# A change to a kernel

A Trainium2 kernel in raw Bass. Each change is traced through the code before it is run; then its result is given, and at the end why.

## The inputs

From the reference program:

~~~python
kernel_name = 'mk_xattn_ffn_d1_seqx_r4_dc12c7'
~~~

The reference program's inputs, by name, type and shape:

~~~text
x: float32 [16, 256, 512]
ctx_2048: float32 [16, 256, 512]
L0_xattn_Wq: float32 [512, 2048]
L0_xattn_Wk: float32 [512, 2048]
L0_xattn_Wv: float32 [512, 2048]
L0_xattn_Wo: float32 [2048, 512]
L0_ffn_w_gate: float32 [2048, 512]
L0_ffn_w_up: float32 [2048, 512]
L0_ffn_w_down: float32 [512, 2048]
~~~

## The kernel

This version passes the check below. Parts that the changes do not touch are left out, as marked.

~~~python
import numpy as np
import concourse.bass as bass
from concourse import mybir
from contextlib import ExitStack
F32 = mybir.dt.float32
F16 = mybir.dt.float16
BF16 = mybir.dt.bfloat16
FP8 = mybir.dt.float8e4
I32 = mybir.dt.int32
ALU = mybir.AluOpType
ACT = mybir.ActivationFunctionType
AX_X = mybir.AxisListType.X
P = 128
B, S, D, H, HD, I = 16, 256, 512, 16, 128, 2048
BLOCK = 32
NBLK = D // BLOCK
KC = D // P
QUAD = 4
NQ = B * H // QUAD
QPB = H // QUAD
ROWS = S // QPB
TILES = B * S // P
CHUNKS = I // 512
FFN_TILES = 48
FFN_FROM, FFN_TO = QPB, QPB + FFN_TILES
PAIRS = 2 * TILES
WCHUNK = 8192
PIECE = 1024
PIECES = WCHUNK // PIECE
SLOTS = 4
EARLY = PIECES - QUAD
QK_AT, V_AT, O_AT = (0, 3, 4, 7), (1, 5), (2, 6)
X_SCALE, W_SCALE, V_SCALE, P_SCALE, C_SCALE = 8.0, 128.0, 8.0, 4096.0, 16.0
QK_OUT = HD ** -0.25 / (X_SCALE * W_SCALE)
V_OUT = V_SCALE / (X_SCALE * W_SCALE)
C_OUT = C_SCALE / (P_SCALE * V_SCALE)
O_OUT = 1.0 / (C_SCALE * W_SCALE)
EXP_MASK = 0x7F800000
TINY = 2.0 ** -100
PARTS = ((0, 0), (0, 1), (1, 0))
def build(nc, xq, kvt, wattn, wffn, xtok, out):
    xqs = nc.dram_tensor("x_scratch", (TILES, P, D), BF16, kind="Internal").ap()
    wqs = nc.dram_tensor("ffn_scratch", (FFN_TILES, P, 4 * P), BF16, kind="Internal").ap()
    ctx = ExitStack()
    with ctx:
        def sb(name, cols, dt, rows=P):
            return ctx.enter_context(nc.sbuf_tensor(name, [rows, cols], dt))
        def bank(name):
            return ctx.enter_context(nc.psum_tensor(name, [P, 512], F32))
        def sem(name):
            return ctx.enter_context(nc.semaphore(name))
        wall = sb("attn_weights", QPB * 2 * WCHUNK, F16)
        xT = sb("xT", 2 * 2 * KC * 2 * P, F16)
        kvT = sb("kvT", 2 * 2 * KC * 2 * P, F16)
        qk = sb("qk", 2 * 512, F16)
        prob = sb("prob", 512, F32)
        psplit = sb("psplit", 2 * 2 * 2 * 256, F16)
        probT = sb("probT", 2 * 512, F16)
        vbuf = sb("vbuf", 2 * 2 * 2 * 256, F16)
        cbuf = sb("cbuf", QUAD * 2 * 256, F16)
        acc = sb("acc", 2 * 2 * D, F32)
# ... lines 62 to 71 left out
        rsum = sb("rsum", 2, F32)
        rrec = sb("rrec", 2, F32)
        wsrc = sb("ffn_w", 512, F32)
        wy = sb("ffn_y", 512, F32)
# ... lines 76 to 98 left out
        def carve(cols, dt=F32):
            at = places[0]
            places[0] += cols * mybir.dt.size(dt) // 4
            assert places[0] <= WCHUNK
            t = space[:, at:places[0]]
            return t if dt == F32 else t.bitcast(dt)
        sil = carve(2 * 512)
        inter = carve(4 * 512)
# ... lines 107 to 113 left out
        FW = 2 * 2 * WCHUNK
        fw = wall[:, FW:FW + FFN_TILES * 512].bitcast(BF16)
        bS, bQK, bC, bV, bPT, bO, bX, bW = [bank(n) for n in
                                            ("b_s", "b_qk", "b_c", "b_v", "b_pt", "b_o", "b_x", "b_w")]
        pW = bPT[:, 0:256].bitcast(BF16)
        o_bank = [bO, bW]
        gate = [bPT, bQK]
        up = [bX, bV]
        first_bank = [bX, bW]
        names = """waited ident_ready zeroed first_x_loaded first_kv_loaded
            first_stats first_aggr first_step first_rstd first_xn first_tr first_hi first_kv_hi first_lo
            stage_loaded0 stage_loaded1 stage_loaded2 stage_loaded3 piece_hi piece_lo_even piece_lo_odd
            x_loaded kv_loaded stats_done aggr_done rstd_step rstd_done xn_ready x_tr x_hi x_lo kv_hi kv_lo
            s_done max_done exp_done sum_scaled rec_done
            qk_done qk_hi qk_lo c_done c_hi c_lo v_done v_hi v_lo p_hi p_lo pt_loaded o_done o_added
            acc_loaded x1_stored
            ffn_loaded ffn_amax ffn_pow ffn_scale ffn_inv ffn_y ffn_exp ffn_magic ffn_add ffn_sub ffn_clip ffn_q
            ffn_tr ffn_moved ffn_stored gate_up_resident down_resident
            t_stats t_aggr t_step t_rstd t_xn x_amax_done x_pow_done x_scale_done x_inv_done x_round x_clip x_q
            xq_stored xqT_loaded0 xqT_loaded1
            gu_done silu_done inner_done i_amax_done i_pow_done i_inv_done i_scale_done i_round_a i_round_b i_clip i_q
            iqT_loaded0 iqT_loaded1 iqT_loaded2 iqT_loaded3 down_done d_moved out_stored0 out_stored1"""
        sm = {n: sem(n) for n in names.split()}
        sm["first_loaded"] = [sem(f"first_loaded{pc}") for pc in range(PIECES)]
        block = ctx.enter_context(nc.Block())
        def wait_apart(eng, name, value):
            eng.wait_ge(sm[name], value)
            eng.sem_inc(sm["waited"], 1)
        def par_tile(buf, n):
            return buf[:, bass.ds((n & 4) * 512, 2048)].rearrange("p (t c h f) -> p t c h f", t=2, c=KC, h=2)
        def prep_slot(buf, m, part):
            v = buf[:, :].rearrange("p (u c h z f) -> p u z h c f", u=4, c=KC, h=2, z=2)
            return v[:, bass.ds((m >> 1) & 3, 1), bass.ds(m & 1, 1), part, :, :].rearrange("p u z c f -> p (u z c) f")
        def attn_w(n, part, off, size):
            return wall[:, bass.ds((n & 3) * (2 * WCHUNK) + part * WCHUNK + off, size)]
        def piece(chunk, pc, part):
            return wall[:, bass.ds(chunk * (2 * WCHUNK) + part * WCHUNK + pc * PIECE, PIECE)]
        def wait_split(eng, chunk, pc):
            eng.wait_ge(sm["piece_lo_odd" if pc % 2 else "piece_lo_even"], chunk * (PIECES // 2) + pc // 2 + 1)
        def staged(chunk, pc):
            if isinstance(chunk, int) and chunk == 0:
                return first_stage[:, pc * PIECE:(pc + 1) * PIECE]
            return stages[pc % SLOTS]
        def first_slot(buf, tile_, part):
            return buf[:, tile_ * 1024:(tile_ + 1) * 1024].rearrange("p (c h f) -> p h c f", c=KC, h=2)[:, part]
        def first_kv(m):
            return first_kv_rows[:, m * KC * ROWS:(m + 1) * KC * ROWS].rearrange("p (c f) -> p c f", c=KC)
        def half(buf, part, size=512):
            return buf[:, part * size:(part + 1) * size]
        def by_block(t):
            return t.rearrange("p (b e) -> p b e", e=BLOCK)
        def spread(t):
            return t[:, :, None].to_broadcast([P, t.shape[1], BLOCK])
        def p_part(k, q, part):
            at = (k % 2) * 1024 + q * 512 + part * 256
            return psplit[:, at:at + 256]
        @block.sync
        def _(eng):
            def load_piece(g, slot):
                eng.dma_start(stages[slot],
                              wattn[bass.ds(g, 1), :, :].rearrange("g p f -> p (g f)")
                              ).then_inc(sm[f"stage_loaded{slot}"], 16)
# ... lines 176 to 183 left out
            def transpose_p(i, half_):
                wait_apart(eng, "p_lo", i + 1)
                wait_apart(eng, "c_done", i + 1)
                eng.dma_start_transpose(probT[:, :].rearrange("p (j f) -> p j f", j=8),
                                        half(psplit, half_, 1024)).then_inc(sm["pt_loaded"], 16)
            def reload(g):
                eng.wait_ge(sm["piece_lo_odd" if g % 2 else "piece_lo_even"], g // 2 + 1)
                load_piece(g + SLOTS, g % SLOTS)
            def load_ffn(w):
                eng.dma_start(wsrc[:, :], wffn[bass.ds(w, 1), :, :].rearrange("g p f -> p (g f)")
                              ).then_inc(sm["ffn_loaded"], 16)
            def store_ffn(w):
                eng.wait_ge(sm["ffn_moved"], w + 1)
                eng.dma_start(wqs[bass.ds(w, 1), :, :].rearrange("g p f -> p (g f)"), wt[:, :]
                              ).then_inc(sm["ffn_stored"], 16)
            def ffn_quad(n, store=True, load=True):
                for k in range(QUAD):
                    transpose_p(4 * n + k, k % 2)
                    if store and k == 0:
                        store_ffn(n - FFN_FROM - 1)
                    if load and k == 1:
                        w = n - FFN_FROM
                        eng.wait_ge(sm["ffn_y"], w + 1)
                        load_ffn(w + 1)
# ... lines 208 to 223 left out
            def load_x_tile(t, at):
                if not isinstance(t, int) or t >= 2:
                    wait_apart(eng, "gu_done", 4 * (t - 1))
                wait_apart(eng, "xq_stored", 16 * (t + 1))
                eng.dma_start_transpose(half(xqT, at).rearrange("p (c f) -> p c f", c=KC),
                                        xqs[bass.ds(t, 1), :, :].rearrange("g p f -> p (g f)")
                                        ).then_inc(sm[f"xqT_loaded{at}"], 16)
            def transpose_inner(v, at):
                wait_apart(eng, "i_q", v + 1)
                if not isinstance(v, int) or v >= 4:
                    wait_apart(eng, "down_done", v - 3)
                eng.dma_start_transpose(half(iqT, at, 1024).rearrange("p (j f) -> p j f", j=8),
                                        half(iq, at % 2, 1024)).then_inc(sm[f"iqT_loaded{at}"], 16)
            def tile(t, at, more=True):
                if more:
                    load_x_tile(t + 1, 1 - at)
                for h in range(2):
                    transpose_inner(2 * t + h, 2 * at + h)
# ... lines 242 to 251 left out
        def _(eng):
# ... lines 253 to 262 left out
            def load_x(r):
                eng.dma_start(xrow[:, :], xq[bass.ds((r + QPB) & (NQ - 1), 1), :, :].rearrange("g p f -> p (g f)")
                              ).then_inc(sm["x_loaded"], 16)
            def load_kv(r):
                eng.dma_start(kvrow[:, :], kvt[bass.ds((r + QPB) & (NQ - 1), 1), :, :].rearrange("g p f -> p (g f)")
                              ).then_inc(sm["kv_loaded"], 16)
            def rstd(rows, width, aggr, step, done, m):
                def then(ins, k):
                    ins.then_inc(sm[step], 1)
                    wait_apart(eng, step, 5 * m + k)
# ... lines 273 to 282 left out
            def split_piece(chunk, pc):
                wait_apart(eng, "piece_hi", chunk * PIECES + pc + 1)
                eng.tensor_tensor(piece(chunk, pc, 1), staged(chunk, pc), piece(chunk, pc, 0), ALU.subtract
                                  ).then_inc(sm["piece_lo_odd"], 1)
            def prep(r):
                rstd(ROWS, 1, "aggr_done", "rstd_step", "rstd_done", r)
                wait_apart(eng, "xn_ready", r + 1)
                load_x(r + 1)
                split = 0 if not isinstance(r, int) or r >= QPB else QUAD // 2 if r == QPB - 1 else QUAD
                for k in range(QUAD):
                    if k == 2:
                        wait_apart(eng, "kv_lo", r + 1)
                        load_kv(r + 1)
                    if k < split:
                        g = EARLY + 2 * k + 1
                        split_piece(r + g // PIECES, g % PIECES)
            def round_ffn(w):
                eng.wait_ge(sm["ffn_magic"], w + 1)
                eng.tensor_tensor(wr, wy[:, :], wc, ALU.add).then_inc(sm["ffn_add"], 1)
                eng.wait_ge(sm["ffn_add"], w + 1)
                eng.tensor_tensor(wr, wr, wc, ALU.subtract).then_inc(sm["ffn_sub"], 1)
                wait_apart(eng, "ffn_sub", w + 1)
                eng.tensor_scalar(wr, wr, 6.0, -6.0, ALU.min, ALU.max).then_inc(sm["ffn_clip"], 1)
                eng.wait_ge(sm["ffn_clip"], w + 1)
                eng.wait_ge(sm["ffn_tr"], w)
                eng.tensor_tensor(by_block(wb[:, :]), by_block(wr), spread(ws), ALU.mult).then_inc(sm["ffn_q"], 1)
            def tile_rstd(b):
                def then(ins, k):
                    ins.then_inc(sm["t_step"], 1)
                    wait_apart(eng, "t_step", 5 * b + k)
# ... lines 313 to 321 left out
            def x_round(t, j):
                wait_apart(eng, "x_inv_done", t + 1)
                if not isinstance(t, int) or t > 0:
                    wait_apart(eng, "x_clip", t)
                eng.tensor_tensor(by_block(x8), by_block(half(xn, j)), spread(x_inv), ALU.mult, saturate=False
                                  ).then_inc(sm["x_round"], 1)
            def x_rescale(t):
                wait_apart(eng, "x_clip", t + 1)
                wait_apart(eng, "x_scale_done", t + 1)
                eng.tensor_tensor(by_block(xq_b), by_block(xq_b), spread(x_scale), ALU.mult).then_inc(sm["x_q"], 1)
                wait_apart(eng, "x_q", t + 1)
                eng.dma_start(xqs[bass.ds(t, 1), :, :].rearrange("g p f -> p (g f)"), xq_b
                              ).then_inc(sm["xq_stored"], 16)
            def store_x1(b, slot):
                wait_apart(eng, "o_added", 2 * (b + 1))
                eng.dma_start(out[bass.ds(2 * b, 2), :, :].rearrange("t p d -> p t d"), slot
                              ).then_inc(sm["x1_stored"], 16)
            def batch(s, ffn=False, more=True, prepare=True):
                slot = acc[:, bass.ds((s & 1) * 2 * D, 2 * D)].rearrange("p (t d) -> p t d", t=2)
                first_s = isinstance(s, int) and s == 0
# ... lines 342 to 375 left out
            with eng.Fori(13, 15) as s:
                batch(s)
            batch(B - 1, more=False, prepare=False)
            x_rescale(2 * B - 3)
            store_x1(B - 1, acc[:, 0:2 * D].rearrange("p (t d) -> p t d", t=2))
            def round_b(v, h):
                wait_apart(eng, "i_inv_done", v + 1)
                if not isinstance(v, int) or v >= 2:
                    wait_apart(eng, "i_clip", v - 1)
                eng.tensor_tensor(by_block(half(i8, 2 * h + 1)), by_block(half(inter, 2 * h + 1)),
                                  spread(i_inv[:, NBLK:2 * NBLK]), ALU.mult, saturate=False
                                  ).then_inc(sm["i_round_b"], 1)
            def rescale(v, h):
                wait_apart(eng, "i_clip", v + 1)
                wait_apart(eng, "i_scale_done", v + 1)
                q = half(iq, h, 1024)
                eng.tensor_tensor(by_block(q), by_block(q), spread(i_scale), ALU.mult).then_inc(sm["i_q"], 1)
            def add_out(t, at):
                wait_apart(eng, "d_moved", t + 1)
                eng.dma_start(out[bass.ds(t, 1), :, :].rearrange("g p f -> p (g f)"), half(dsum, at),
                              accum_op=ALU.add).then_inc(sm[f"out_stored{at}"], 16)
# ... lines 397 to 427 left out
        def _(eng):
            def hi(dst, src, scale, ready, value, done):
                eng.wait_ge(sm[ready], value)
                eng.activation(dst, src, ACT.Copy, scale=scale).then_inc(sm[done], 1)
            def split_piece(chunk, pc):
                if isinstance(chunk, int) and chunk == 0:
                    eng.wait_ge(sm["first_loaded"][pc], 16)
                else:
                    eng.wait_ge(sm[f"stage_loaded{pc % SLOTS}"],
                                16 * ((chunk - 1) * (PIECES // SLOTS) + pc // SLOTS + 1))
                last = eng.activation(piece(chunk, pc, 0), staged(chunk, pc), ACT.Copy, scale=W_SCALE)
                if pc % 2:
                    last = eng.activation(staged(chunk, pc), staged(chunk, pc), ACT.Copy, scale=W_SCALE)
                last.then_inc(sm["piece_hi"], 1)
            def x_prep(m):
                hi(prep_slot(xT, m + QPB, 0), bX[:, 0:KC * ROWS].rearrange("p (c f) -> p c f", c=KC), X_SCALE,
                   "x_tr", m + 1, "x_hi")
            def kv_prep(m):
                hi(prep_slot(kvT, m + QPB, 0), kvrow[:, :].rearrange("p (c f) -> p c f", c=KC), X_SCALE,
                   "kv_loaded", 16 * (m + 1), "kv_hi")
            def quad(n, front=True, split=0, ffn=False, prepare=True):
                for k in range(QUAD):
                    i = 4 * n + k
                    if front or k == 0:
                        eng.wait_ge(sm["max_done"], i + 1)
                        eng.wait_ge(sm["p_lo"], i)
                        for q in range(2):
                            last = eng.activation(half(prob, q, 256), half(bS, q, 256), ACT.Exp,
                                                  bias=nmax[:, q:q + 1], scale=1.0, accum_out=rsum[:, q:q + 1])
                        last.then_inc(sm["exp_done"], 1)
                        if not isinstance(n, int) or i >= 2:
                            eng.wait_ge(sm["pt_loaded"], 16 * (i - 1))
                        eng.wait_ge(sm["rec_done"], i + 1)
                        for q in range(2):
                            last = eng.activation(p_part(k, q, 0), half(prob, q, 256), ACT.Copy, scale=rrec[:, q:q + 1])
                        last.then_inc(sm["p_hi"], 1)
                    if front:
                        hi(half(qk, 0), bQK[:, :], QK_OUT, "qk_done", i + 1, "qk_hi")
                    if front or k < 2:
                        hi(half(cbuf, 2 * ((k + 2) % 4), 256), bC[:, 0:256], C_OUT, "c_done", i + 1, "c_hi")
                    if front:
                        hi(half(vbuf, 2 * k, 256), bV[:, 0:256], V_OUT, "v_done", i + 1, "v_hi")
                    if prepare and k == 1:
                        kv_prep(n)
                    if prepare and k == 2:
                        x_prep(n)
                    if ffn and k == 0:
                        w = n - FFN_FROM - 1
                        eng.wait_ge(sm["ffn_tr"], w + 1)
                        if not isinstance(w, int) or w > 0:
                            eng.wait_ge(sm["ffn_stored"], 16 * w)
                        eng.activation(wt[:, :], pW, ACT.Copy).then_inc(sm["ffn_moved"], 1)
                    if isinstance(n, int) and n == NQ and k == 0:
                        eng.preload_act_table(ACT.Silu)
                        silu(0, 0)
                        silu(0, 1)
                    if k < split:
                        for g in (EARLY + 2 * k, EARLY + 2 * k + 1):
                            split_piece(n + g // PIECES, g % PIECES)
            def load_resident(w0, w1, quads, done):
                eng.wait_ge(sm["v_done"], 4 * quads)
                eng.wait_ge(sm["o_done"], 4 * quads)
                eng.dma_start(fw[:, w0 * 512:w1 * 512].rearrange("p (w f) -> p w f", w=w1 - w0),
                              wqs[w0:w1].rearrange("w p f -> p w f")).then_inc(sm[done], 16)
            def silu(t, k):
                u = 4 * t + k
                eng.wait_ge(sm["gu_done"], u + 1)
                if not isinstance(t, int) or u >= 2:
                    eng.wait_ge(sm["inner_done"], u - 1)
                eng.activation(half(sil, k % 2), gate[k % 2][:, :], ACT.Silu).then_inc(sm["silu_done"], 1)
            eng.preload_act_table(ACT.Exp)
            split_piece(0, 0)
            for m in range(QPB):
                hi(prep_slot(kvT, m, 0), first_kv(m), X_SCALE, "first_kv_loaded", 16, "first_kv_hi")
            split_piece(0, 1)
            for tile_ in range(2):
                hi(first_slot(xT, tile_, 0), first_bank[tile_][:, :].rearrange("p (c f) -> p c f", c=KC), X_SCALE,
                   "first_tr", tile_ + 1, "first_hi")
            for pc in range(2, EARLY):
# ... lines 507 to 511 left out
            quad(FFN_FROM)
            quad(FFN_FROM + 1, ffn=True)
            with eng.Fori(FFN_FROM + 2, FFN_TO + 1) as n:
                quad(n, ffn=True)
            with eng.Fori(FFN_TO + 1, NQ - 4) as n:
                quad(n)
            for n in range(NQ - 4, NQ - 1):
                quad(n, prepare=False)
            eng.wait_ge(sm["ffn_stored"], 16 * FFN_TILES)
            load_resident(0, 32, NQ - 1, "gate_up_resident")
            quad(NQ - 1, prepare=False)
            load_resident(32, FFN_TILES, NQ, "down_resident")
            quad(NQ, front=False, prepare=False)
            def move_down(t, at):
                eng.wait_ge(sm["down_done"], 2 * t + 2)
                if not isinstance(t, int) or t >= 2:
                    eng.wait_ge(sm[f"out_stored{at}"], 8 * (t - at))
                eng.activation(half(dsum, at), o_bank[at][:, :], ACT.Copy).then_inc(sm["d_moved"], 1)
            def scale(v):
                eng.wait_ge(sm["i_pow_done"], v + 1)
                if not isinstance(v, int) or v > 0:
                    eng.wait_ge(sm["i_q"], v)
                eng.activation(i_scale, i_pow, ACT.Copy, scale=16.0).then_inc(sm["i_scale_done"], 1)
            def tile(t, at, begun=0, out_=True):
                for h in range(2):
                    for k in (2 * h, 2 * h + 1):
                        if k >= begun:
                            silu(t, k)
                    if out_ and h == 0:
                        move_down(t - 2, at)
                    scale(2 * t + h)
            tile(0, 0, begun=2, out_=False)
            tile(1, 1, out_=False)
# ... lines 545 to 552 left out
        def _(eng):
            eng.wait_ge(sm["ident_ready"], 6)
            def lo(dst, src, hi_part, scale, ready, value, done):
                eng.wait_ge(sm[ready], value)
                eng.scalar_tensor_tensor(out=dst, in0=src, scalar=scale, in1=hi_part,
                                         op0=ALU.mult, op1=ALU.subtract).then_inc(sm[done], 1)
            def split_piece(chunk, pc):
                g = chunk * PIECES + pc
                lo(piece(chunk, pc, 1), staged(chunk, pc), piece(chunk, pc, 0),
                   W_SCALE, "piece_hi", g + 1, "piece_lo_even")
            def x_stats(m):
                eng.wait_ge(sm["x_loaded"], 16 * (m + 1))
                eng.bn_stats(stat[0:ROWS, 0:6], xrow[:, :]).then_inc(sm["stats_done"], 1)
                wait_apart(eng, "stats_done", m + 1)
                eng.bn_aggr(mv[0:ROWS, 0:2], stat[0:ROWS, 0:6]).then_inc(sm["aggr_done"], 1)
            def apply(dst, src, rows, tile_=0):
                return eng.tensor_scalar(dst, src, mv[0:rows, 2 * tile_:2 * tile_ + 1], rs[0:rows, tile_:tile_ + 1],
                                         ALU.subtract, ALU.mult)
            def x_apply(m):
                eng.wait_ge(sm["x_tr"], m)
                eng.wait_ge(sm["rstd_done"], m + 1)
                apply(xnorm[:, :], xrow[:, :], ROWS).then_inc(sm["xn_ready"], 1)
            def x_lo(m):
                lo(prep_slot(xT, m + QPB, 1), bX[:, 0:KC * ROWS].rearrange("p (c f) -> p c f", c=KC),
                   prep_slot(xT, m + QPB, 0), X_SCALE, "x_hi", m + 1, "x_lo")
            def kv_lo(m):
                lo(prep_slot(kvT, m + QPB, 1), kvrow[:, :].rearrange("p (c f) -> p c f", c=KC),
                   prep_slot(kvT, m + QPB, 0), X_SCALE, "kv_hi", m + 1, "kv_lo")
            def ffn_scales(w):
                eng.wait_ge(sm["ffn_loaded"], 16 * (w + 1))
                eng.tensor_reduce(wa[:, :], by_block(wsrc[:, :]), AX_X, ALU.max, apply_absolute_value=True
                                  ).then_inc(sm["ffn_amax"], 1)
                scales(wa[:, :], wp[:, :], ws[:, :], wi[:, :], w, 0.25, "ffn_amax", "ffn_pow", "ffn_scale", "ffn_inv",
                       ffn_free=w)
            def scales(a, p, s, inv, m, factor, amax, pw, scale, inverse, ffn_free=None):
                eng.wait_ge(sm[amax], m + 1)
                eng.tensor_scalar(p.bitcast(I32), a.bitcast(I32), EXP_MASK, None, ALU.bitwise_and
                                  ).then_inc(sm[pw], 1)
                eng.wait_ge(sm[pw], m + 1)
                if ffn_free is not None:
                    eng.wait_ge(sm["ffn_q"], ffn_free)
                eng.tensor_scalar(s, p, TINY, factor, ALU.max, ALU.mult).then_inc(sm[scale], 1)
                eng.wait_ge(sm[scale], m + 1)
                eng.tensor_scalar(inv.bitcast(I32), s.bitcast(I32), -1.0, float(254 << 23), ALU.mult, ALU.add
                                  ).then_inc(sm[inverse], 1)
                wait_apart(eng, inverse, m + 1)
            def ffn_y(w):
                eng.wait_ge(sm["ffn_q"], w)
                eng.tensor_tensor(by_block(wy[:, :]), by_block(wsrc[:, :]), spread(wi), ALU.mult).then_inc(sm["ffn_y"], 1)
                eng.wait_ge(sm["ffn_y"], w + 1)
                eng.tensor_scalar(wc.bitcast(I32), wy[:, :].bitcast(I32), EXP_MASK, None, ALU.bitwise_and
                                  ).then_inc(sm["ffn_exp"], 1)
                eng.wait_ge(sm["ffn_exp"], w + 1)
                eng.tensor_scalar(wc, wc, 1.0, 1.5 * 2.0 ** 22, ALU.max, ALU.mult
                                  ).then_inc(sm["ffn_magic"], 1)
            def inner(t, k):
                v = 2 * t + k // 2
                eng.wait_ge(sm["silu_done"], 4 * t + k + 1)
                if not isinstance(t, int) or v >= 2:
                    eng.wait_ge(sm["i_round_b"], v - 1)
                eng.tensor_tensor(half(inter, k), up[k % 2][:, :], half(sil, k % 2), ALU.mult
                                  ).then_inc(sm["inner_done"], 1)
            def x1_stats(b, j):
                wait_apart(eng, "o_added", 2 * (b + 1))
                eng.bn_stats(tstat[:, 6 * j:6 * j + 6], acc[:, bass.ds(((b + 1) & 1) * (2 * D) + j * D, D)]
                             ).then_inc(sm["t_stats"], 1)
            def x1_aggr(b):
                wait_apart(eng, "t_stats", 2 * (b + 1))
                for j in range(2):
                    last = eng.bn_aggr(tmv[:, 2 * j:2 * j + 2], tstat[:, 6 * j:6 * j + 6])
                last.then_inc(sm["t_aggr"], 1)
            def x1_apply(b, j):
                t = 2 * b + j
                eng.wait_ge(sm["t_rstd"], b + 1)
                if not isinstance(b, int) or b > 0:
                    wait_apart(eng, "x_round", t - 1)
                eng.tensor_scalar(half(xn, j), acc[:, bass.ds(((b + 1) & 1) * (2 * D) + j * D, D)],
                                  tmv[:, 2 * j:2 * j + 1], trs[:, j:j + 1], ALU.subtract, ALU.mult
                                  ).then_inc(sm["t_xn"], 1)
            def x_reduce(t, j):
                eng.wait_ge(sm["t_xn"], t + 1)
                eng.tensor_reduce(x_amax, by_block(half(xn, j)), AX_X, ALU.max, apply_absolute_value=True
                                  ).then_inc(sm["x_amax_done"], 1)
            def x_scales(t):
                if not isinstance(t, int) or t > 0:
                    wait_apart(eng, "x_q", t)
                powers_of(x_amax, x_pow, "x_amax_done", t, "x_pow_done")
                inverse_of(x_pow, x_inv, "x_pow_done", t, "x_inv_done")
                eng.tensor_scalar(x_scale, x_pow, 16.0, None, ALU.mult).then_inc(sm["x_scale_done"], 1)
            def x_clip(t):
                eng.wait_ge(sm["x_round"], t + 1)
                if not isinstance(t, int) or t > 0:
                    wait_apart(eng, "xq_stored", 16 * t)
                eng.tensor_scalar(xq_b, x8, 7.5 / 64, -7.5 / 64, ALU.min, ALU.max).then_inc(sm["x_clip"], 1)
            def powers_of(amax, pw, ready, m, done):
                eng.wait_ge(sm[ready], m + 1)
                eng.tensor_scalar(pw.bitcast(I32), amax.bitcast(I32), EXP_MASK, None, ALU.bitwise_and
                                  ).then_inc(sm[done], 1)
            def inverse_of(pw, inv, ready, m, done):
                eng.wait_ge(sm[ready], m + 1)
                eng.tensor_scalar(inv.bitcast(I32), pw.bitcast(I32), -1.0, float(250 << 23), ALU.mult, ALU.add
                                  ).then_inc(sm[done], 1)
# ... lines 655 to 669 left out
                    x_scales(2 * b + 1)
                if q == 4 and k == 3:
                    x_clip(2 * b + 1)
            def quad(n, front=True, split=0, ffn=False, prepare=True, s=0, q=0):
                w = n - FFN_FROM
                ends = q == QPB
                for k in range(QUAD):
                    i = 4 * n + k
                    if front or k == 0:
                        eng.wait_ge(sm["s_done"], i + 1)
                        eng.tensor_reduce(nmax[:, :], bS[:, :].rearrange("p (q f) -> p q f", q=2), AX_X, ALU.max,
                                          negate=True).then_inc(sm["max_done"], 1)
                    if front or k == 0:
                        eng.wait_ge(sm["exp_done"], i + 1)
                        eng.tensor_scalar(rsum[:, :], rsum[:, :], 1.0 / P_SCALE, None, ALU.mult
                                          ).then_inc(sm["sum_scaled"], 1)
                        eng.wait_ge(sm["sum_scaled"], i + 1)
                        eng.reciprocal(rrec[:, :], rsum[:, :]).then_inc(sm["rec_done"], 1)
                        eng.wait_ge(sm["p_hi"], i + 1)
                        for z in range(2):
                            last = eng.scalar_tensor_tensor(
                                out=p_part(k, z, 1), in0=half(prob, z, 256), scalar=rrec[:, z:z + 1],
                                in1=p_part(k, z, 0), op0=ALU.mult, op1=ALU.subtract)
                        last.then_inc(sm["p_lo"], 1)
                    if front:
                        lo(half(qk, 1), bQK[:, :], half(qk, 0), QK_OUT, "qk_hi", i + 1, "qk_lo")
                    if front or k < 2:
                        at = 2 * ((k + 2) % 4)
                        lo(half(cbuf, at + 1, 256), bC[:, 0:256], half(cbuf, at, 256), C_OUT, "c_hi", i + 1, "c_lo")
                    if front:
                        lo(half(vbuf, 2 * k + 1, 256), bV[:, 0:256], half(vbuf, 2 * k, 256), V_OUT,
                           "v_hi", i + 1, "v_lo")
                    if prepare and k == 0:
                        x_stats(n)
                    if ffn and k == 0:
                        ffn_scales(w)
                    if prepare and k == 1:
                        x_apply(n)
                        kv_lo(n)
                    if ffn and k == 1:
                        ffn_y(w)
                    if prepare and k == 2:
                        x_lo(n)
                    if isinstance(n, int) and n == NQ and k == 0:
                        inner(0, 0)
                        inner(0, 1)
                    if ends and k >= 2:
                        eng.wait_ge(sm["o_done"], i + 1)
                        if k == 2:
                            eng.wait_ge(sm["acc_loaded"], 16 * (s + 1))
                        a = acc[:, bass.ds(((s + 1) & 1) * (2 * D) + (k % 2) * D, D)]
                        eng.scalar_tensor_tensor(out=a, in0=o_bank[k % 2][:, :], scalar=O_OUT, in1=a, op0=ALU.mult,
                                                 op1=ALU.add).then_inc(sm["o_added"], 1)
                    if q and (not isinstance(s, int) or s > 0):
                        x1_step(s - 1, q, k)
                    if k < split:
                        g = EARLY + 2 * k
                        split_piece(n + g // PIECES, g % PIECES)
# ... lines 728 to 738 left out
            for m in range(QPB):
                lo(prep_slot(kvT, m, 1), first_kv(m), prep_slot(kvT, m, 0), X_SCALE,
                   "first_kv_hi", m + 1, "first_lo")
            for tile_ in range(2):
                lo(first_slot(xT, tile_, 1), first_bank[tile_][:, :].rearrange("p (c f) -> p c f", c=KC),
                   first_slot(xT, tile_, 0), X_SCALE, "first_hi", tile_ + 1, "first_lo")
            for pc in range(2, EARLY, 2):
# ... lines 746 to 749 left out
            quad(QPB - 1, split=QUAD // 2)
            quad(FFN_FROM, ffn=True, s=0, q=QPB)
            for q in range(1, QPB + 1):
                quad(QPB + q, ffn=True, s=1, q=q)
            with eng.Fori(2, FFN_TILES // QPB) as s:
                for q in range(1, QPB + 1):
                    quad(QPB * s + q, ffn=True, s=s, q=q)
            for n in range(FFN_TILES + 1, NQ + 1):
                s = (n - 1) // QPB
                quad(n, front=(n < NQ), ffn=(n < FFN_TO), prepare=(n < NQ - 4), s=s, q=n - QPB * s)
            def reduce(v, h):
                eng.wait_ge(sm["inner_done"], 2 * v + 2)
                eng.tensor_reduce(i_amax, by_block(half(inter, h, 1024)), AX_X, ALU.max, apply_absolute_value=True
                                  ).then_inc(sm["i_amax_done"], 1)
            def scales(v):
                if not isinstance(v, int) or v > 0:
                    wait_apart(eng, "i_scale_done", v)
                powers_of(i_amax, i_pow, "i_amax_done", v, "i_pow_done")
                inverse_of(i_pow, i_inv, "i_pow_done", v, "i_inv_done")
            def round_a(v, h):
                wait_apart(eng, "i_inv_done", v + 1)
                eng.tensor_tensor(by_block(half(i8, 2 * h)), by_block(half(inter, 2 * h)), spread(i_inv[:, 0:NBLK]),
                                  ALU.mult, saturate=False).then_inc(sm["i_round_a"], 1)
            def clip(t, at, h):
                v = 2 * t + h
                eng.wait_ge(sm["i_round_a"], v + 1)
                wait_apart(eng, "i_round_b", v + 1)
                if not isinstance(t, int) or t >= 1:
                    wait_apart(eng, f"iqT_loaded{2 * (1 - at) + h}", 8 * (t - 1 - (1 - at)) + 16)
                eng.tensor_scalar(half(iq, h, 1024), half(i8, h, 1024), 7.5 / 64, -7.5 / 64, ALU.min, ALU.max
                                  ).then_inc(sm["i_clip"], 1)
            def tile(t, at, begun=0, last_batch=False):
# ... lines 782 to 815 left out
        def _(eng):
            eng.wait_ge(sm["ident_ready"], 6)
            eng.wait_ge(sm["zeroed"], 3)
            def product(out, pairs):
                for a, (l, r) in enumerate(pairs):
                    last = eng.matmul(out, l, r, start=(a == 0), stop=(a == len(pairs) - 1))
                return last
            def x_transpose(m):
                eng.wait_ge(sm["xn_ready"], m + 1)
                wait_apart(eng, "x_lo", m)
                for c in range(KC):
                    last = eng.transpose(bX[:, c * ROWS:(c + 1) * ROWS], xnorm[:, c * P:(c + 1) * P],
                                         ident[0:ROWS, 0:ROWS])
                last.then_inc(sm["x_tr"], 1)
            def ffn_rhs(tile0, c):
                return (fw[:, tile0 * 512:(tile0 + 4) * 512]
                        .rearrange("p (r c f) -> p r c f", r=4, c=4)[:, :, c, :])
            def gate_up(t, k, at):
                u = 4 * t + k
                if k == 0:
                    eng.wait_ge(sm[f"xqT_loaded{at}"], 8 * (t - at) + 16)
                if not isinstance(t, int) or u >= 2:
                    eng.wait_ge(sm["inner_done"], u - 1)
                for first, dst in ((0, gate), (16, up)):
                    last = product(dst[k % 2][:, :], [
                        (half(xqT, at)[:, c * P:(c + 1) * P], ffn_rhs(first + 4 * k, c)) for c in range(KC)])
                last.then_inc(sm["gu_done"], 1)
            def scores(i):
                eng.wait_ge(sm["qk_lo"], i)
                eng.wait_ge(sm["exp_done"], i)
                for q in range(2):
                    last = product(half(bS, q, 256), [
                        (qk[:, a * 512 + q * P:a * 512 + (q + 1) * P], qk[:, b * 512 + 256:b * 512 + 512])
                        for a, b in PARTS])
                last.then_inc(sm["s_done"], 1)
            def context(i, k):
                eng.wait_ge(sm["pt_loaded"], 16 * i)
                eng.wait_ge(sm["c_lo"], i)
                eng.wait_ge(sm["v_lo"], min(i, 4 * NQ) if isinstance(i, int) else i)
                pair, hh = (1 if k < 2 else 0), k % 2
                last = product(bC[:, 0:256].rearrange("p (q f) -> p q f", q=2), [
                    (vbuf[:, ((pair * 2 + kt) * 2 + a) * 256 + hh * P:((pair * 2 + kt) * 2 + a) * 256 + (hh + 1) * P],
                     probT[:, :].rearrange("p (q a t f) -> p q a t f", q=2, a=2, t=2)[:, :, b, kt, :])
                    for kt in range(2) for a, b in PARTS])
                last.then_inc(sm["c_done"], 1)
            def project(n, k, batch, place, fresh=False):
                if place == 1 and k < 2 and (not isinstance(batch, int) or batch > 0):
                    eng.wait_ge(sm["o_added"], 2 * batch - 1 + k)
                if fresh and k % 2 == 0:
                    wait_split(eng, n, O_AT[k // 2])
                pairs = [
                    (cbuf[:, (s * 2 + a) * 256 + (k % 2) * P:(s * 2 + a) * 256 + (k % 2 + 1) * P],
                     attn_w(n, b, O_AT[s // 2] * PIECE + (s % 2) * 512, 512))
                    for s in (2 * (k // 2), 2 * (k // 2) + 1) for a, b in PARTS]
                for at, (l, r) in enumerate(pairs):
                    last = eng.matmul(o_bank[k % 2][:, :], l, r, start=(place == 1 and k < 2 and at == 0),
                                      stop=(place == 0 and k >= 2 and at == len(pairs) - 1))
                last.then_inc(sm["o_done"], 1)
            def quad(n, fresh=False, ffn=False, prepare=True):
                q = n % QPB if isinstance(n, int) else None
                quad_at(n, (n + QPB - 1) // QPB - 1, q, fresh, ffn, prepare)
            def quad_at(n, batch, place, fresh=False, ffn=False, prepare=True):
                xb, kb = par_tile(xT, n), par_tile(kvT, n)
                for k in range(QUAD):
                    i = 4 * n + k
                    scores(i)
                    if fresh:
                        wait_split(eng, n, QK_AT[k])
                    for which, src in ((0, xb), (1, kb)):
                        last = product(half(bQK, which, 256).rearrange("p (t f) -> p t f", t=2), [
                            (attn_w(n, a, QK_AT[k] * PIECE + (which * KC + c) * P, P), src[:, :, c, b, :])
                            for c in range(KC) for a, b in PARTS])
                    last.then_inc(sm["qk_done"], 1)
                    context(i, k)
                    if fresh and k % 2 == 0:
                        wait_split(eng, n, V_AT[k // 2])
                    last = product(bV[:, 0:256], [
                        (kb[:, k % 2, c, a, :], attn_w(n, b, V_AT[k // 2] * PIECE + c * 256, 256))
                        for c in range(KC) for a, b in PARTS])
                    last.then_inc(sm["v_done"], 1)
                    if prepare and k == 2:
                        x_transpose(n)
                    if ffn and k == 0:
                        w = n - FFN_FROM - 1
                        eng.wait_ge(sm["ffn_q"], w + 1)
                        if not isinstance(w, int) or w > 0:
                            eng.wait_ge(sm["ffn_moved"], w)
                        for c in range(4):
                            last = eng.transpose(pW[:, c * P:(c + 1) * P], wb[:, c * P:(c + 1) * P], identb[:, :])
                        last.then_inc(sm["ffn_tr"], 1)
                    if isinstance(n, int) and n == 0:
                        eng.sem_inc(sm["o_done"], 1)
                    else:
                        project(n, k, batch, place, fresh)
            for tile_ in range(2):
                eng.wait_ge(sm["first_xn"], tile_ + 1)
                for c in range(KC):
                    last = eng.transpose(first_bank[tile_][:, c * P:(c + 1) * P],
                                         first_norm[:, tile_ * D + c * P:tile_ * D + (c + 1) * P], ident[:, :])
                last.then_inc(sm["first_tr"], 1)
            def ready(n):
                eng.wait_ge(sm["x_lo"], n)
                eng.wait_ge(sm["kv_lo"], n)
            eng.wait_ge(sm["first_lo"], QPB + 2)
            quad(0, fresh=True)
            for n in range(1, QPB):
                ready(n)
                quad(n, fresh=True)
            ready(FFN_FROM)
            quad(FFN_FROM)
            for q in range(1, QPB + 1):
                ready(FFN_FROM + q)
                quad(FFN_FROM + q, ffn=True)
            with eng.Fori(2, FFN_TO // QPB) as s:
                for q in range(1, QPB + 1):
                    ready(QPB * s + q)
                    quad_at(QPB * s + q, s, q % QPB, ffn=True)
            for n in range(FFN_TO + 1, NQ):
                if n < NQ - 4:
                    ready(n)
                quad(n, prepare=(n < NQ - 4))
            def down(t, at, h):
                eng.wait_ge(sm[f"iqT_loaded{2 * at + h}"], 8 * (t - at) + 16)
                if h == 0 and (not isinstance(t, int) or t >= 2):
                    eng.wait_ge(sm["d_moved"], t - 1)
                for k in range(2):
                    for c in range(4):
                        from_ = (at * 2 + h) * 1024 + k * 512 + c * P
                        last = eng.matmul(o_bank[at][:, :], iqT[:, from_:from_ + P], ffn_rhs(32 + 4 * (2 * h + k), c),
                                          start=(h == 0 and k == 0 and c == 0), stop=(h == 1 and k == 1 and c == 3))
                last.then_inc(sm["down_done"], 1)
            i = 4 * NQ
            scores(i)
            context(i, 0)
            project(NQ, 0, B - 1, 0)
            project(NQ, 1, B - 1, 0)
            eng.wait_ge(sm["gate_up_resident"], 16)
            eng.wait_ge(sm["ffn_moved"], FFN_TILES)
            eng.wait_ge(sm["x_lo"], NQ - 4)
            gate_up(0, 0, 0)
            gate_up(0, 1, 0)
            context(i + 1, 1)
            eng.wait_ge(sm["c_lo"], i + 2)
            project(NQ, 2, B - 1, 0)
            project(NQ, 3, B - 1, 0)
            def tile(t, at, begun=0):
                for h in range(2):
                    for k in (2 * h, 2 * h + 1):
                        if k >= begun:
                            gate_up(t, k, at)
                    if not isinstance(t, int) or t - 2 + h >= 0:
                        down(t - 2 + h, (at + h) % 2, 1 - h)
            tile(0, 0, begun=2)
            eng.wait_ge(sm["down_resident"], 16)
            eng.wait_ge(sm["o_added"], 2 * B)
            tile(1, 1)
            tile(2, 0)
# ... lines 973 to 979 left out
def kernel(x, ctx_2048, L0_xattn_Wq, L0_xattn_Wk, L0_xattn_Wv, L0_xattn_Wo,
# ... lines 981 to 983 left out
    x, kv = np.asarray(x), np.asarray(ctx_2048)
    xq = x.reshape(NQ, ROWS, D)
    kvt = kv.reshape(NQ, ROWS, KC, P).transpose(0, 3, 2, 1).reshape(NQ, P, KC * ROWS)
    wq = np.asarray(L0_xattn_Wq)
    wk = np.asarray(L0_xattn_Wk)
# ... lines 989 to 1002 left out
    for name, a in arrays.items():
        arrays[name] = a = np.ascontiguousarray(a)
        args.append(nc.dram_tensor(name, a.shape, mybir.dt.from_np(a.dtype), kind="ExternalInput").ap())
    out = nc.dram_tensor("out", (TILES, P, D), F32, kind="ExternalOutput").ap()
# ... lines 1007 to 1010 left out
~~~

## The check

Each version is built for the chip and then run in the instruction-level simulator with its race detector on. The run must end, and the outputs must be finite and agree with the reference within bounds. A version can fail by a data race, a semaphore race, a deadlock, NaN or inf, wrong values, a read of memory that it has not written, or a refusal by the build. The simulator fills memory that was never written with NaN and refuses most reads of bytes that still belong to an earlier tile.

## Change 1, to the kernel above

~~~diff
--- before.py
+++ after.py
@@ -125,7 +125,7 @@
             stage_loaded0 stage_loaded1 stage_loaded2 stage_loaded3 piece_hi piece_lo_even piece_lo_odd
             x_loaded kv_loaded stats_done aggr_done rstd_step rstd_done xn_ready x_tr x_hi x_lo kv_hi kv_lo
             s_done max_done exp_done sum_scaled rec_done
-            qk_done qk_hi qk_lo c_done c_hi c_lo v_done v_hi v_lo p_hi p_lo pt_loaded o_done o_added
+            qk_hi qk_lo c_done c_hi c_lo v_done v_hi v_lo p_hi p_lo pt_loaded o_done o_added
             acc_loaded x1_stored
             ffn_loaded ffn_amax ffn_pow ffn_scale ffn_inv ffn_y ffn_exp ffn_magic ffn_add ffn_sub ffn_clip ffn_q
             ffn_tr ffn_moved ffn_stored gate_up_resident down_resident
@@ -448,6 +448,8 @@
             def quad(n, front=True, split=0, ffn=False, prepare=True):
                 for k in range(QUAD):
                     i = 4 * n + k
+                    if front:
+                        hi(half(qk, 0), bQK[:, :], QK_OUT, "s_done", i + 1, "qk_hi")
                     if front or k == 0:
                         eng.wait_ge(sm["max_done"], i + 1)
                         eng.wait_ge(sm["p_lo"], i)
@@ -455,19 +457,18 @@
                             last = eng.activation(half(prob, q, 256), half(bS, q, 256), ACT.Exp,
                                                   bias=nmax[:, q:q + 1], scale=1.0, accum_out=rsum[:, q:q + 1])
                         last.then_inc(sm["exp_done"], 1)
+                    if front:
+                        hi(half(vbuf, 2 * k, 256), bV[:, 0:256], V_OUT, "v_done", i + 1, "v_hi")
+                    if front or k == 0:
                         if not isinstance(n, int) or i >= 2:
                             eng.wait_ge(sm["pt_loaded"], 16 * (i - 1))
                         eng.wait_ge(sm["rec_done"], i + 1)
                         for q in range(2):
-                            last = eng.activation(p_part(k, q, 0), half(prob, q, 256), ACT.Copy, scale=rrec[:, q:q + 1])
-                        last.then_inc(sm["p_hi"], 1)
-                    if front:
-                        hi(half(qk, 0), bQK[:, :], QK_OUT, "qk_done", i + 1, "qk_hi")
+                            eng.activation(p_part(k, q, 0), half(prob, q, 256), ACT.Copy, scale=rrec[:, q:q + 1]
+                                           ).then_inc(sm["p_hi"], 1)
                     if front or k < 2:
                         hi(half(cbuf, 2 * ((k + 2) % 4), 256), bC[:, 0:256], C_OUT, "c_done", i + 1, "c_hi")
-                    if front:
-                        hi(half(vbuf, 2 * k, 256), bV[:, 0:256], V_OUT, "v_done", i + 1, "v_hi")
-                    if prepare and k == 1:
+                    if prepare and k == 0:
                         kv_prep(n)
                     if prepare and k == 2:
                         x_prep(n)
@@ -599,6 +600,7 @@
             def ffn_y(w):
                 eng.wait_ge(sm["ffn_q"], w)
                 eng.tensor_tensor(by_block(wy[:, :]), by_block(wsrc[:, :]), spread(wi), ALU.mult).then_inc(sm["ffn_y"], 1)
+            def ffn_magic(w):
                 eng.wait_ge(sm["ffn_y"], w + 1)
                 eng.tensor_scalar(wc.bitcast(I32), wy[:, :].bitcast(I32), EXP_MASK, None, ALU.bitwise_and
                                   ).then_inc(sm["ffn_exp"], 1)
@@ -679,37 +681,41 @@
                         eng.wait_ge(sm["s_done"], i + 1)
                         eng.tensor_reduce(nmax[:, :], bS[:, :].rearrange("p (q f) -> p q f", q=2), AX_X, ALU.max,
                                           negate=True).then_inc(sm["max_done"], 1)
+                    if front:
+                        lo(half(qk, 1), bQK[:, :], half(qk, 0), QK_OUT, "qk_hi", i + 1, "qk_lo")
+                    if prepare and k == 0:
+                        x_stats(n)
+                    if prepare and k == 1:
+                        kv_lo(n)
+                    if ffn and k == 2:
+                        ffn_magic(w)
+                    if prepare and k == 3:
+                        x_lo(n)
                     if front or k == 0:
                         eng.wait_ge(sm["exp_done"], i + 1)
                         eng.tensor_scalar(rsum[:, :], rsum[:, :], 1.0 / P_SCALE, None, ALU.mult
                                           ).then_inc(sm["sum_scaled"], 1)
                         eng.wait_ge(sm["sum_scaled"], i + 1)
                         eng.reciprocal(rrec[:, :], rsum[:, :]).then_inc(sm["rec_done"], 1)
-                        eng.wait_ge(sm["p_hi"], i + 1)
+                    if front:
+                        lo(half(vbuf, 2 * k + 1, 256), bV[:, 0:256], half(vbuf, 2 * k, 256), V_OUT,
+                           "v_hi", i + 1, "v_lo")
+                    if front or k == 0:
                         for z in range(2):
+                            eng.wait_ge(sm["p_hi"], 2 * i + z + 1)
                             last = eng.scalar_tensor_tensor(
                                 out=p_part(k, z, 1), in0=half(prob, z, 256), scalar=rrec[:, z:z + 1],
                                 in1=p_part(k, z, 0), op0=ALU.mult, op1=ALU.subtract)
                         last.then_inc(sm["p_lo"], 1)
-                    if front:
-                        lo(half(qk, 1), bQK[:, :], half(qk, 0), QK_OUT, "qk_hi", i + 1, "qk_lo")
                     if front or k < 2:
                         at = 2 * ((k + 2) % 4)
                         lo(half(cbuf, at + 1, 256), bC[:, 0:256], half(cbuf, at, 256), C_OUT, "c_hi", i + 1, "c_lo")
-                    if front:
-                        lo(half(vbuf, 2 * k + 1, 256), bV[:, 0:256], half(vbuf, 2 * k, 256), V_OUT,
-                           "v_hi", i + 1, "v_lo")
-                    if prepare and k == 0:
-                        x_stats(n)
                     if ffn and k == 0:
                         ffn_scales(w)
                     if prepare and k == 1:
                         x_apply(n)
-                        kv_lo(n)
                     if ffn and k == 1:
                         ffn_y(w)
-                    if prepare and k == 2:
-                        x_lo(n)
                     if isinstance(n, int) and n == NQ and k == 0:
                         inner(0, 0)
                         inner(0, 1)
@@ -841,7 +847,6 @@
                         (half(xqT, at)[:, c * P:(c + 1) * P], ffn_rhs(first + 4 * k, c)) for c in range(KC)])
                 last.then_inc(sm["gu_done"], 1)
             def scores(i):
-                eng.wait_ge(sm["qk_lo"], i)
                 eng.wait_ge(sm["exp_done"], i)
                 for q in range(2):
                     last = product(half(bS, q, 256), [
@@ -851,7 +856,6 @@
             def context(i, k):
                 eng.wait_ge(sm["pt_loaded"], 16 * i)
                 eng.wait_ge(sm["c_lo"], i)
-                eng.wait_ge(sm["v_lo"], min(i, 4 * NQ) if isinstance(i, int) else i)
                 pair, hh = (1 if k < 2 else 0), k % 2
                 last = product(bC[:, 0:256].rearrange("p (q f) -> p q f", q=2), [
                     (vbuf[:, ((pair * 2 + kt) * 2 + a) * 256 + hh * P:((pair * 2 + kt) * 2 + a) * 256 + (hh + 1) * P],
@@ -878,15 +882,15 @@
                 xb, kb = par_tile(xT, n), par_tile(kvT, n)
                 for k in range(QUAD):
                     i = 4 * n + k
-                    scores(i)
                     if fresh:
                         wait_split(eng, n, QK_AT[k])
+                    eng.wait_ge(sm["qk_lo"], i)
                     for which, src in ((0, xb), (1, kb)):
-                        last = product(half(bQK, which, 256).rearrange("p (t f) -> p t f", t=2), [
+                        product(half(bQK, which, 256).rearrange("p (t f) -> p t f", t=2), [
                             (attn_w(n, a, QK_AT[k] * PIECE + (which * KC + c) * P, P), src[:, :, c, b, :])
                             for c in range(KC) for a, b in PARTS])
-                    last.then_inc(sm["qk_done"], 1)
-                    context(i, k)
+                    scores(i)
+                    eng.wait_ge(sm["v_lo"], i)
                     if fresh and k % 2 == 0:
                         wait_split(eng, n, V_AT[k // 2])
                     last = product(bV[:, 0:256], [
@@ -906,7 +910,9 @@
                     if isinstance(n, int) and n == 0:
                         eng.sem_inc(sm["o_done"], 1)
                     else:
+                        eng.wait_ge(sm["c_lo"], i)
                         project(n, k, batch, place, fresh)
+                    context(i, k)
             for tile_ in range(2):
                 eng.wait_ge(sm["first_xn"], tile_ + 1)
                 for c in range(KC):
@@ -945,10 +951,13 @@
                                           start=(h == 0 and k == 0 and c == 0), stop=(h == 1 and k == 1 and c == 3))
                 last.then_inc(sm["down_done"], 1)
             i = 4 * NQ
+            eng.wait_ge(sm["qk_lo"], i)
             scores(i)
-            context(i, 0)
+            eng.wait_ge(sm["c_lo"], i)
             project(NQ, 0, B - 1, 0)
             project(NQ, 1, B - 1, 0)
+            eng.wait_ge(sm["v_lo"], i)
+            context(i, 0)
             eng.wait_ge(sm["gate_up_resident"], 16)
             eng.wait_ge(sm["ffn_moved"], FFN_TILES)
             eng.wait_ge(sm["x_lo"], NQ - 4)
~~~

### Trace

1. The hunks in diff order.
 - `names`: `qk_done` is gone.
 - ACT `quad`: the `qk` hi copy of `bQK` comes first and waits `s_done`. The `bV` hi copy sits between Exp and the p copies. `p_hi` is incremented once per q. `kv_prep` moves from k=1 to k=0.
 - DVE `ffn_y` is split and `ffn_magic(w)` becomes its own function.
 - DVE `quad`: `qk_lo`, `x_stats`, `kv_lo` (k=1), `ffn_magic` (k=2) and `x_lo` (now k=3) come before the `exp_done` wait. `v_lo` comes before `p_lo`. The p wait becomes `2 * i + z + 1`.
 - PE: `scores` loses its `qk_lo` wait and `context` loses its `v_lo` wait. The step order becomes QK, scores, V, transposes, project, context, with waits on `qk_lo`, `v_lo` and `c_lo` at i.
 - PE tail: the same waits are explicit, and project 0 and 1 come before `context(i, 0)`.

2. bQK and `qk`. PE at step i waits `qk_lo >= i`, writes bQK, then `scores(i)` reads `qk` and increments `s_done` to i+1. Does `s_done` cover the QK matmuls, which now carry no increment? The Trainium skill's TensorE page states that MATMULs start and complete in program order, so an increment on a later matmul covers them. ACT then reads bQK and writes `half(qk, 0)` after `scores(i)` has read it; DVE follows through `qk_hi`. At i=0, `qk_lo >= 0` passes and scores reads the initial `qk`, as in the old order. At i=1, `qk_lo >= 1` orders both the bQK overwrite and the read of `qk`. At i=256 the tail waits `qk_lo` 256, which also clears bQK for `gate_up(0, 1, 0)`.

3. bS, `nmax`, `prob`, `rsum`. `scores(i)` waits `exp_done >= i`, and Exp waited `max_done`. `nmax` at i is rewritten after DVE waited `exp_done` i in the previous step. Exp(i) waits `p_lo >= i`, which follows every DVE read of `prob` and `rsum`.

4. Counting `p_hi`. Each step has two increments, so before step i the count is 2i. Step 0 waits 1 then 2; step 100 waits 201 and 202; step 256 (k=0 only) waits 513 and 514. No other printed waiter exists. `rrec` at i+1 is overwritten only after DVE waited `p_hi` 2i+2, so both ACT copies have read it. `psplit` reuse is guarded by `pt_loaded` 16(i-1), transposes through i-2 complete, and the parity matches.

5. Can `vbuf` be overwritten before the later-placed context reads it? V at k writes slot k after `v_done` i+1. Pair 0 (k=0,1) is read by contexts at k=2,3, pair 1 by contexts at k=0,1. For i=4n the last pair 0 reader is context(4n-1), which precedes V(4n) on PE. For i=4n+2 the last pair 1 reader is context(4n+1), again earlier. For the values read, context(4n+2) needs V(4n) and V(4n+1): `v_lo >= 4n+2` was waited before V in that step. Context(4n) needs V through 4n-1, covered by 4n. The tail waits 256, and `context(i+1, 1)` needs no more. bV for `gate_up(0, 1)` is released by that wait as well.

6. `cbuf`. Step k fills slot (k+2)%4. Project at k=0 reads slots 0,1 and needs `c_lo` 4n; at k=2 it reads 2,3 and needs 4n+2. The inserted `c_lo` wait at i gives both. For the overwrite, `c_done` now follows project(i), so slot 2 at k=0 is written after all projects of the previous quad. In the tail, projects 0 and 1 need `c_lo` 256, waited for. Projects 2 and 3 keep i+2.

7. Does `pt_loaded` form a cycle with the late context? Context(i) needs transpose(i-1), which needs `p_lo` i and `c_done` i. DVE step i-1 reaches `p_lo` with `s_done`, `exp_done`, `v_hi` and `p_hi` of that step. V(i-1) precedes context(i-1), so `v_done` never waits on it. `probT` is rewritten by transpose(i) after `c_done` i+1, that is after context(i). No loop appears here.

8. Fresh quads: `c_done` now follows the V and O split waits. At k=2 these are pieces 5 and 6 and at k=0 pieces 1 and 2. Piece 6 is split by DVE at the end of k=1. Piece 5 needs ACT's k=0 work and `xn_ready` from DVE k=1. QK piece 7 at k=3 needs GpSimd's k=1 share. Could their loads sit behind transpose(4n+2)? That transpose needs `p_lo` of step 2, which DVE reaches only after splitting piece 6, and ACT reaches step 2 only after piece 7's hi copy. Their loads therefore already had to precede it. Pieces 1 and 2 belong to the previous quad.

9. `kv_prep` at k=0 writes slot n+4 in the other parity half. For n=4b its readers are quads 4b-4 to 4b-1; ACT has just waited `c_done` 4n+1, later on PE than all of them. Its `kv_loaded` 16(n+1) comes from `prep(n-1)` after `kv_lo` n. DVE `kv_lo` at k=1 waits `kv_hi` n+1, issued at ACT k=0, so it is reachable. GpSimd reloads `kvrow` only after `kv_lo`.

10. `x_lo` at k=3 waits `x_hi` from ACT k=2, which waits PE's transpose at k=2. PE next touches bX at `x_transpose(n+1)` after `x_lo` n+1, and `ready(n+1)` needs DVE step 3 of quad n, whose PE inputs are all earlier. `x_stats` early reads `xrow` after its load; `mv` was last read by `x_apply` of the preceding quad, whose `xn_ready` GpSimd waited for before it issued that load, and its GpSimd reader finished before that apply.

11. FFN. `ffn_magic(w)` reads `wy` after `ffn_y` w+1. `ffn_y(w)` has already waited `ffn_q` w, so GpSimd's use of `wc` is finished. Sync reloads `wsrc` after `ffn_y`, and magic never reads `wsrc`. PE's wait on `ffn_q` w+1 now stands before context, so GpSimd must finish `round_ffn(w)` without context(4(n+1)). Its printed inputs are DVE k=2 of quad n and `ffn_tr` w, both earlier. `x_apply` preceded magic in the old code too. The batch order on GpSimd and `x1_step` are partly left out, so a cycle through them is neither shown nor excluded.

12. Output banks and resident weights. `project` keeps its `o_added` wait, and DVE's `o_done` i+1 is reached before context. `load_resident` waits `v_done` and `o_done` 252 or 256. QK precedes V in a step, so chunk 2 or 3 has no pending reader.

13. Weighing: no printed access is left unordered and no printed wait cycle closes. The riskiest new arrangement is context after V, whose `vbuf` reads rest on `eng.wait_ge(sm["v_lo"], i)` and on PE order. The remaining doubt is the hidden GpSimd schedule around `round_ffn`. The forecast is a pass.

Verdict before the run: it passes the check (chance of passing: 86 in 100).

### Result

The version failed with a data race.

~~~text
RaceCondition: Single-core race (core 0)
READ(xT) without proper synchronization with prior op WRITE(xT) which is DVE instruction #2826, but this READ is only synchronized with DVE instructions through #2825.
Prior Instruction I-5653 : DVE TensorScalarPtr wait:S[x_hi]>=60 out=[dt.float16@xT_set+3264:[[4096, 128], [256, 4], [1, 64]]] in=[dt.float32@b_x_set:[[512, 128], [1, 256]], 8, dt.float16@xT_set+3136:[[4096, 128], [256, 4], [1, 64]]] op0=AluOpType.mult reverse0=False op1=AluOpType.subtract reverse1=False apply_transpose=False is_tensor_scalar_addr=False is_scalar_tensor_tensor=True is_tensor_tensor_scan=False negate_second_output=False  update:S[x_lo]++1
Current Instruction I-12061 :  PE Matmult out=[dt.float32@b_qk_set:[[512, 128], [1, 256]]] in=[dt.float16@xT_set+2176:[[4096, 128], [1024, 2], [1, 128]], dt.float16@attn_weights_set:[[65536, 128], [1, 128]]] start_tensor_calc=False stop_tensor_calc=False tile_size=(128, 128) tile_position=(0, 0) 
~~~

## Trying a fix

The prior op waits `x_hi` 60, so it is `x_lo(59)`, writing quad 63's low part at `xT` offset 3264 = 3072 + 128 + 64. The current op reads from 2176 with steps over both tiles: c=0, low part, upper parity half. `par_tile` spans a batch's four quads, so quad 60 already reads quad 63's slot. `ready(n)` is skipped for n=60 by `if n < NQ - 4:`. Formerly `x_lo(59)` ran at k=2, before DVE published `qk_lo` 240 at k=3, and PE's wait on 240 covered it. The change's `if prepare and k == 3:` with `x_lo(n)` places the write directly after that increment, hence #2825 against #2826. Quad 60 needs its own `x_lo` 60 wait. Calling `ready(60)` supplies it and keeps the new DVE order; earlier quads already call `ready`, and quads 61 to 63 follow on PE.

~~~diff
--- before.py
+++ after.py
@@ -938,5 +938,5 @@
                     quad_at(QPB * s + q, s, q % QPB, ffn=True)
             for n in range(FFN_TO + 1, NQ):
-                if n < NQ - 4:
+                if n <= NQ - 4:
                     ready(n)
                 quad(n, prepare=(n < NQ - 4))
~~~

`ready(60)` waits for `x_lo` and `kv_lo` to reach 60, exactly their final counts, so quad 60 starts after the last preparation writes. `x_lo(59)` itself waits `x_hi` 60, which rests on PE's transpose in quad 59 at k=2, and the waits ahead of it on DVE at k=3, `s_done` 240 and `qk_hi` 240, rest on PE work before quad 60 too, so no cycle closes. No buffer or semaphore is added. What remains is a second fault behind this one, in the tail or in the left-out GpSimd order; every printed dependence there holds, so a pass is expected. Chance of passing: 88 in 100.

The patched version passed the check.

The pass confirms that the missing `x_lo` order was the fault; the patched version was not run on a chip. The patch cures it and gives up no part of the change. `kv_lo` 60 was already covered by `qk_lo` 240. The cause's "earlier quads already call `ready`" is false for quad 0, which waits `first_lo` at `QPB + 2` instead. No other printed place needs mending.

## Why change 1 failed

The deciding rule comes from the code and the race message: a wait covers the DVE work up to the increment that it counts, and nothing after it on that queue. Before the change, `scores(240)` stood ahead of quad 60's QK matmuls. Its wait on `qk_lo` 240 covered their read of the last slot, and so did its wait on `exp_done` 240, since Exp waits `max_done` 240 and DVE published that after `x_lo(59)`. After the change the `exp_done` wait comes behind the QK matmuls, and both `max_done` 240 and `qk_lo` 240 are published before `x_lo(59)`. The Trainium skill's overview says that engines synchronize only through semaphores, so a chip could read the old low part; it was not run there.

The trace in hindsight. Step 10 went wrong: "PE next touches bX at `x_transpose(n+1)` after `x_lo` n+1, and `ready(n+1)` needs DVE step 3 of quad n". It tested the bX bank and the absence of a cycle, and took a `ready` call before the next quad for granted. It never asked who reads the `xT` columns that the moved `x_lo` writes. The printed PE loop skips `ready` for quads 60 to 63, since NQ is 64. Tracing that boundary with `qk_lo` 240 would have shown the missing order. Step 13, "no printed access is left unordered", is false for the same reason. Step 9 listed the readers for the `kvT` overwrite, and the `xT` write got no such list. The patched version restores the order at that boundary.

To carry over. When a producer moves past another increment on its queue, list the readers of its output and the exact wait each relies on. Do this also at each loop boundary where an explicit wait is skipped, because the other increment may have been the only cover.
